# Final stage: splitting the work of combining the two expert results for the first part after the expert loop (Scalar weighting, GpSimd and Vector adds)

A Trainium2 kernel in raw Bass, reviewed for correctness before it was run.

## The reference

~~~python
import numpy as np
import jax
import jax.numpy as jnp
def _softmax(x, axis=-1):
    return jax.nn.softmax(x, axis=axis)
def _gelu(x):
    return jax.nn.gelu(x, approximate=True)
def _silu(x):
    return jax.nn.silu(x)
def _sigmoid(x):
    return jax.nn.sigmoid(x)
def _layernorm(x, axis=-1, eps=1e-05):
    m = jnp.mean(x, axis=axis, keepdims=True)
    v = jnp.var(x, axis=axis, keepdims=True)
    return (x - m) / jnp.sqrt(v + eps)
def _scatter_add(tgt, idx, src, axis=0):
    return tgt.at[idx].add(src)
def _segment_sum(src, seg, n):
    return jax.ops.segment_sum(src, seg, n)
kernel_name = 'mk_sandwich_d1_jaxref_r8_592bdd'
def setup_inputs(seed: int=0):
    np.random.seed(seed)
    _w = jnp.asarray
    def _L0_attn_setup():
        import jax, jax.numpy as jnp
        import numpy as np
        import math
        D_MODEL = 128
        LN_EPS = 1e-05
        def _layer_norm(x):
            mu = jnp.mean(x, axis=-1, keepdims=True)
            var = jnp.var(x, axis=-1, keepdims=True)
            return (x - mu) * jax.lax.rsqrt(var + LN_EPS)
        key = jax.random.key(seed)
        ks = jax.random.split(key, 5)
        B, S, D = (4, 256, D_MODEL)
        scale = 1.0 / math.sqrt(D)
        x = jax.random.normal(ks[0], (B, S, D), dtype=jnp.float32)
        Wq = jax.random.normal(ks[1], (D, D), dtype=jnp.float32) * scale
        Wk = jax.random.normal(ks[2], (D, D), dtype=jnp.float32) * scale
        Wv = jax.random.normal(ks[3], (D, D), dtype=jnp.float32) * scale
        Wo = jax.random.normal(ks[4], (D, D), dtype=jnp.float32) * scale
        b = jnp.zeros((D,), dtype=jnp.float32)
        layerscale = 0.0001 * jnp.ones((D,), dtype=jnp.float32)
        return {'x': x, 'Wq': Wq, 'bq': b, 'Wk': Wk, 'bk': b, 'Wv': Wv, 'bv': b, 'Wo': Wo, 'bo': b, 'layerscale': layerscale}
    _L0_attn_in = _L0_attn_setup()
    def _L0_ffn_setup():
        import jax, jax.numpy as jnp
        import numpy as np
        B, S, H, E, K, I = (4, 256, 128, 8, 2, 512)
        GATE_EPS = 1e-06
        LN_EPS = 1e-05
        key = jax.random.key(seed)
        k0, k1, k2, k3 = jax.random.split(key, 4)
        x = jax.random.normal(k0, (B, S, H), jnp.float32)
        gate_w = jax.random.normal(k1, (E, H), jnp.float32) * np.float32(np.sqrt(2.0 / (H + E)))
        expert_bias = jnp.zeros((E,), jnp.float32)
        w_up = jax.random.normal(k2, (E, I, H), jnp.float32) * np.float32(np.sqrt(2.0 / (H + I)))
        w_down = jax.random.normal(k3, (E, H, I), jnp.float32) * np.float32(np.sqrt(2.0 / (H + I)))
        return {'x': x, 'gate_w': gate_w, 'expert_bias': expert_bias, 'w_up': w_up, 'w_down': w_down}
    _L0_ffn_in = _L0_ffn_setup()
    _d = {'L0_attn_x': _L0_attn_in['x'], 'L0_attn_Wq': _L0_attn_in['Wq'], 'L0_attn_bq': _L0_attn_in['bq'], 'L0_attn_Wk': _L0_attn_in['Wk'], 'L0_attn_bk': _L0_attn_in['bk'], 'L0_attn_Wv': _L0_attn_in['Wv'], 'L0_attn_bv': _L0_attn_in['bv'], 'L0_attn_Wo': _L0_attn_in['Wo'], 'L0_attn_bo': _L0_attn_in['bo'], 'L0_attn_layerscale': _L0_attn_in['layerscale'], 'L0_ffn_gate_w': _L0_ffn_in['gate_w'], 'L0_ffn_expert_bias': _L0_ffn_in['expert_bias'], 'L0_ffn_w_up': _L0_ffn_in['w_up'], 'L0_ffn_w_down': _L0_ffn_in['w_down']}
    _x0 = _d['L0_attn_x']
    _d['L0_attn_x'] = jax.random.normal(jax.random.fold_in(jax.random.key(seed), 1), (4, 1024, 128), dtype=_x0.dtype)
    del _x0
    return _d
def reference(L0_attn_x, L0_attn_Wq, L0_attn_bq, L0_attn_Wk, L0_attn_bk, L0_attn_Wv, L0_attn_bv, L0_attn_Wo, L0_attn_bo, L0_attn_layerscale, L0_ffn_gate_w, L0_ffn_expert_bias, L0_ffn_w_up, L0_ffn_w_down):
    def _L0_attn_ref(x, Wq, bq, Wk, bk, Wv, bv, Wo, bo, layerscale):
        import jax, jax.numpy as jnp
        import numpy as np
        import math
        D_MODEL = 128
        LN_EPS = 1e-05
        def _layer_norm(x):
            mu = jnp.mean(x, axis=-1, keepdims=True)
            var = jnp.var(x, axis=-1, keepdims=True)
            return (x - mu) * jax.lax.rsqrt(var + LN_EPS)
        B, S, D = x.shape
        q = jnp.einsum('bsd,ed->bse', x, Wq) + bq
        k = jnp.einsum('bsd,ed->bse', x, Wk) + bk
        v = jnp.einsum('bsd,ed->bse', x, Wv) + bv
        qn = _layer_norm(q)
        kn = _layer_norm(k)
        scores = jnp.einsum('bse,bte->bst', qn, kn) / jnp.sqrt(jnp.float32(D))
        attn = jax.nn.sigmoid(scores - jnp.log(jnp.float32(S)))
        out = jnp.einsum('bst,bte->bse', attn, v)
        proj = jnp.einsum('bsd,ed->bse', out, Wo) + bo
        return proj * layerscale
    def _L0_ffn_ref(x, gate_w, expert_bias, w_up, w_down):
        import jax, jax.numpy as jnp
        import numpy as np
        B, S, H, E, K, I = (4, 256, 128, 8, 2, 512)
        GATE_EPS = 1e-06
        LN_EPS = 1e-05
        logits = jnp.einsum('bsh,eh->bse', x, gate_w) + expert_bias
        weights = jax.nn.softmax(logits, axis=-1)
        top_w, top_i = jax.lax.top_k(weights, K)
        top_w = top_w / (jnp.sum(top_w, axis=-1, keepdims=True) + GATE_EPS)
        sparse_w = jnp.sum(jax.nn.one_hot(top_i, E, dtype=weights.dtype) * top_w[..., None], axis=-2)
        out = jnp.zeros_like(x)
        for e in range(E):
            h = jax.nn.gelu(jnp.einsum('bsh,ih->bsi', x, w_up[e]), approximate=False)
            y = jnp.einsum('bsi,hi->bsh', h, w_down[e])
            out = out + sparse_w[..., e:e + 1] * y
        mu = jnp.mean(out, axis=-1, keepdims=True)
        var = jnp.mean(jnp.square(out - mu), axis=-1, keepdims=True)
        out = (out - mu) * jax.lax.rsqrt(var + LN_EPS)
        return out + x
    x = L0_attn_x
    x = x + _layernorm(_L0_attn_ref(_layernorm(x, axis=-1), L0_attn_Wq, L0_attn_bq, L0_attn_Wk, L0_attn_bk, L0_attn_Wv, L0_attn_bv, L0_attn_Wo, L0_attn_bo, L0_attn_layerscale), axis=-1)
    x = x + _layernorm(_L0_ffn_ref(_layernorm(x, axis=-1), L0_ffn_gate_w, L0_ffn_expert_bias, L0_ffn_w_up, L0_ffn_w_down), axis=-1)
    return x
_drawn_inputs = setup_inputs
def setup_inputs(seed=0):
    import zlib
    import numpy as np
    out = dict(_drawn_inputs(seed))
    spreads = {'L0_attn_bq': (0.0, 0.8),
     'L0_attn_bk': (0.0, 0.8),
     'L0_attn_bv': (0.0, 0.344),
     'L0_attn_bo': (0.0, 0.615),
     'L0_attn_layerscale': (9.999999747378752e-05, 0.6),
     'L0_ffn_expert_bias': (0.0, 0.1)}
    factors = {'L0_attn_Wq': 3.2, 'L0_attn_Wk': 3.131, 'L0_attn_Wv': 3.313, 'L0_attn_Wo': 2.683}
    for name, (base, spread) in spreads.items():
        noise = np.random.default_rng([zlib.crc32(name.encode()), seed]).standard_normal(out[name].shape)
        drawn = base * np.exp(spread * noise) if base else spread * noise
        out[name] = jnp.asarray(drawn.astype(out[name].dtype))
    for name, factor in factors.items():
        out[name] = (out[name] * factor).astype(out[name].dtype)
    return out
~~~

## The kernel before

This version passed the check below.

Parts that the change does not touch are left out, as marked.

~~~python
from contextlib import ExitStack
import numpy as np
import concourse.bass as bass
from concourse import mybir
F32 = mybir.dt.float32
F32R = mybir.dt.float32r
I32 = mybir.dt.int32
U32 = mybir.dt.uint32
ALU = mybir.AluOpType
ACT = mybir.ActivationFunctionType
AX = mybir.AxisListType
P = 128
LN_EPS = 1e-5
GATE_EPS = 1e-6
class Count:
    def __init__(self, sem):
        self.sem, self.n = sem, 0
    def up(self, ins):
        self.n += 1
        ins.then_inc(self.sem, 1)
    def settle(self, eng, ins):
        self.up(ins)
        eng.wait_ge(self.sem, self.n)
def build_program(nc, x, Wq, bq, Wk, bk, Wv, bv, Wo, bo, layerscale, gate_w, expert_bias, w_up, w_down, out):
    B, S, D = x.shape
    E, I, _ = w_up.shape
    assert D == P and S % 512 == 0 and I == 512
    BT = S // P
    NT = B * BT
    HALVES = 2
    HT = NT // HALVES
    HB = B // HALVES
    TOPK = 2
    FT = (HT * P * TOPK + E * (P - 1)) // P
    TILES = HALVES * FT
    STEPS = TILES + 3
    UNROLL = 4
    PEEL = 21
    LOOP = (FT - 6 - PEEL) // UNROLL - 1
    AFTER = PEEL + UNROLL * LOOP
    BESIDE = FT + 8
    LATE = AFTER - 3
    ROUTED_AT = 16
    ROWS_AT = 1
    PACK = UNROLL + 3
    IC = I // P
    QG = S // 512
    GT = 512 // P
    LOG_S = float(np.log(np.float32(S)))
    K_SCALE = float(1.0 / np.sqrt(np.float32(D)))
    REC = D + 2
    xs = [nc.dram_tensor(f"sorted_x{h}", [FT * P, REC], F32, kind="Internal").ap() for h in range(HALVES)]
    zs_dram = [nc.dram_tensor(f"results{h}", [TOPK * (HT + FT) * P, D], F32, kind="Internal").ap() for h in range(HALVES)]
    x_t = x.rearrange("b (t p) d -> p (b t) d", p=P)
    out_t = out.rearrange("b (t p) d -> p (b t) d", p=P)
    with ExitStack() as ctx:
        def sb(name, shape, dt=F32):
            return ctx.enter_context(nc.sbuf_tensor(name, shape, dt))
        def sem(name):
            return ctx.enter_context(nc.semaphore(name))
        X = sb("X", [P, NT, D])
# ... lines 62 to 89 left out
        QK = sb("QK", [P, BT, 2, P])
        V = sb("V", [P, 2, BT, D])
# ... lines 92 to 96 left out
        L = sb("L", [P, NT, E])
# ... lines 98 to 104 left out
        std_f = sb("std_f", [P, BT])
        r_qkp = sb("r_qkp", [P, 3, BT])
        nv, ntm = (sb(n, [P, 3 * BT]) for n in ("newton_v", "newton_t"))
        desc = sb("desc", [P, E])
        seg = sb("seg", [P, E * HT])
        thr = sb("thr", [P, HT])
        tix = sb("tix", [P, FT])
        m1 = sb("m1", [P, HT])
        m2 = sb("m2", [P, HT])
        kk = sb("kk", [P, HT])
        oh = [sb(f"oh{k}", [P, HT, E]) for k in range(TOPK)]
        ra = sb("ra", [P, HT, E])
        rb = sb("rb", [P, HT, E])
        ED = sb("ED", [P, HT, E + 1])
        zs = sb("zs", [P, HT])
        chosen = sb("chosen", [P, HT, E])
        incl = sb("incl", [P, E, HT])
        tot = sb("tot", [P, E, HT])
        gtt = sb("gtt", [P, E, HT])
        ntile = sb("ntile", [P, E])
        endt = sb("endt", [P, E])
        base = sb("base", [P, E])
        ext = sb("ext", [P, FT, E])
        exf = sb("exf", [P, FT])
        exp_packed = sb("exp_packed", [P, FT])
        experts = sb("experts", [P, HALVES, FT], I32)
        gates = sb("gates", [P, HALVES, TOPK, HT])
        slots_f = sb("slots_f", [P, HT])
        slots = sb("slots", [P, HALVES, TOPK, HT], U32)
        tile_first = sb("tile_first", [P, HALVES, FT])
        goes_to = sb("goes_to", [P, FT, 2])
        rows_f = sb("rows_f", [P, FT])
        rows = sb("rows", [P, HALVES, FT], U32)
        xin = sb("xin", [P, 4, D])
        xT_hi = sb("xT_hi", [P, 2, P], F32R)
        xT_lo = sb("xT_lo", [P, 2, P], F32R)
        hid = probs[:, 0, :].rearrange("p (a i) -> p a i", a=2)
        hT_hi = kT_hi[:, 0, :].rearrange("p (a i) -> p a i", a=2)
        hT_lo = kT_lo[:, 0, :].rearrange("p (a i) -> p a i", a=2)
        yo = sb("yo", [P, 4, D])
        yo_late = QK[:, :, :, :].rearrange("p t a d -> p (t a) d")
        FP = BT // 2
        PARTS = NT // FP
        v_flat = V[:, :, :, :].rearrange("p a t d -> p (a t d)").rearrange("p (t k d) -> p t k d", k=TOPK, d=D)
        two = [buf[:, a * FP:(a + 1) * FP, :, :] for buf in (QK, v_flat) for a in range(2)]
        fo = [proj[:, a * FP:(a + 1) * FP, :] for a in range(2)]
        oT_flat = oT[:, :].rearrange("p (t d) -> p t d", d=D)
        xn2T_flat = xn2T[:, :].rearrange("p (t d) -> p t d", d=D)
        fz = [buf[:, a * FP:(a + 1) * FP, :] for buf in (oT_flat, xn2T_flat) for a in range(2)]
        psS = ctx.enter_context(nc.psum_tensor("psS", [P, 2, S], F32))
        psO = ctx.enter_context(nc.psum_tensor("psO", [P, S], F32))
        psW = ctx.enter_context(nc.psum_tensor("psW", [P, 2, 512], F32))
        psU = psS[:, 0, :].rearrange("p (a n) -> p a n", a=2)
        psH = psS[:, 1, :].rearrange("p (a n) -> p a n", a=2)
        psX = psO[:, 0:P]
        psY = psO[:, 512:512 + 2 * D]
        x_loaded = [sem(f"x_loaded{b}") for b in range(B)]
        w_loaded = sem("w_loaded")
        row_loaded = sem("row_loaded")
        gate_loaded = sem("gate_loaded")
        scale_loaded = sem("scale_loaded")
        squares = sem("squares")
        up_loaded = [sem(f"up_loaded{i}") for i in range(2)]
        dn_loaded = [sem(f"dn_loaded{i}") for i in range(2)]
        cleared = sem("cleared")
        consts = sem("consts")
        weights_ready = sem("weights_ready")
        step_done = sem("step_done")
        act_drained = sem("act_drained")
        dve_drained = sem("dve_drained")
        scores_done = sem("scores_done")
        probs_ready = sem("probs_ready")
        pv_done = sem("pv_done")
        oT_ready = sem("oT_ready")
        qk_std = sem("qk_std")
        n_std = sem("n_std")
        qs_ready = sem("qs_ready")
        xn2_ready = sem("xn2_ready")
        exp_in = sem("exp_in")
        exp_out = sem("exp_out")
        chosen_ready = sem("chosen_ready")
        routed = sem("routed")
        experts_ready = sem("experts_ready")
        scattered = [sem(f"scattered{h}") for h in range(HALVES)]
        xin_loaded = [sem(f"xin_loaded{i}") for i in range(4)]
        xT_done = sem("xT_done")
        xhi_ready = sem("xhi_ready")
# ... lines 192 to 202 left out
        late_scattered = sem("late_scattered")
        z_loaded = [sem(f"z_loaded{q}") for q in range(PARTS)]
        weighted = sem("weighted")
        mixed = sem("mixed")
        f_var = sem("f_var")
        f_root = sem("f_root")
# ... lines 209 to 211 left out
        final_ready = sem("final_ready")
        stored = [sem(f"stored{q}") for q in range(PARTS)]
        s_dve, s_pool = sem("dve_own"), sem("pool_own")
        def front(b):
# ... lines 216 to 221 left out
        def weights_of(J):
            b, j = divmod(J, BT)
            n = {0: 0, 1: 1, 5: 2, 6: 3}.get(j)
            return [] if n is None else [("wu" if n % 2 == 0 else "wd", 2 * b + n // 2, 0)]
        def own_work(b):
            later = int(b == B - 1)
            return {2 + later: [("std_qkp", b + 1)], 3 + later: [("scale_q", b + 1), ("residual", b - 1)], 4 + later: [("stats_n", b - 1)],
                    6 + later - int(b == HB): [("norm_n", b - 1)]}
        CHOOSE = ("choose_first", "choose_second", "choose_both")
        SLOTS = ("expert_bases", "tokens_places", "token_slots", "tile_experts", "pack_experts", "gates")
# ... lines 232 to 237 left out
        NJ = B * BT
        for J in range(NJ):
            b, j = divmod(J, BT)
            plan.append(("scores", J, None))
            if b > 0 and not (b == B - 1 and j == BT - 1):
                plan += [("step", J, st) for st in back(b - 1).get(j, [])]
            if b + 1 < B:
                plan += [("step", J, st) for st in front(b + 1).get(j, [])]
            plan += [("step", J, st) for st in weights_of(J)]
            plan += [("own", w, None) for w in own_work(b).get(j, [])]
            if j == BT - 1 and b + 2 < B:
                plan += [("step", J, ("xT", b + 2, g)) for g in range(QG)] + [("own", ("stats_x", b + 2), None)]
            if j == BT - 2 and b == HB:
                plan += [("own", (w, 0), None) for w in CHOOSE]
            if j == BT - 1 and b == HB:
                plan += [("step", J, ("rt", 0, 0))] + [("own", (w, 0), None) for w in SLOTS[:3]]
            if j == 0 and b == HB + 1:
                plan += [("own", (w, 0), None) for w in SLOTS[3:]]
            if J > 0:
                plan.append(("pv", J - 1, None))
            if j == 0 and b + 1 < B:
                plan += [("step", J, ("qkv", b + 1, t)) for t in range(3)]
        plan.append(("pv", NJ - 1, None))
        plan += [("step", NJ, s) for s in back(B - 2)[BT - 1]]
        plan += [("step", NJ, s) for s in (("pj", B - 1, 0), ("pj", B - 1, 1))]
        LAST = tuple(f"last_{n}" for n in range(10))
# ... lines 264 to 272 left out
        final_beside = {}
        for q in range(PARTS // 2):
            for n, kinds in {-3: ["mix a"], -2: ["mix b"], 0: ["stat"], 1: ["std a"], 2: ["std b"], 3: ["add"], 4: ["stat2"], 5: ["std2 a"],
                             6: ["std2 b"], 7: ["norm2 a"], 8: ["norm2 b"]}.items():
                final_beside.setdefault(BESIDE + 8 * q + n, []).extend([(kind, q) for kind in kinds])
        final_after = [("mix a", PARTS // 2), ("mix b", PARTS // 2)]
        for c in range(PARTS // 2, PARTS + 1):
            final_after += [(kind, q) for kind, q in (("mix a", c + 1), ("mix b", c + 1), ("add", c - 1)) if PARTS // 2 <= q < PARTS]
            final_after.append(("both_std", c))
            if PARTS // 2 <= c - 1 < PARTS:
                final_after += [("norm2 a", c - 1), ("norm2 b", c - 1)]
        READERS = {"wa": "A", "gt": "V", "wv": "A", "wb": "A", "wc": "A", "xT": "A", "qkv": "V", "qT": "AV", "kT": "AV", "pj": "V",
# ... lines 285 to 298 left out
        def outputs(t):
            return yo_late[:, t - LATE, :] if late(t) else yo[:, t % 4, :]
        def ring_uses(t):
            return len([u for u in range(t % 4, t, 4) if not late(u)])
        def columns_of_round(c):
            return (0 if c < PARTS else FP), (2 * FP if c > PARTS // 2 else FP)
        def r_first(q):
            return r_f[:, q % 2, :, 0:FP]
        def r_second(q):
            return r_f[:, (q + 1) % 2, :, FP:2 * FP]
        block = ctx.enter_context(nc.Block())
        @block.sync
        def _(sp):
# ... lines 312 to 331 left out
            def load_results(q):
                h = q * FP // HT
                if q * FP % HT == 0:
                    sp.wait_ge(late_scattered, 16 * (FT - LATE))
                    for t in (range(LATE - 4, LATE) if h == 0 else range(TILES - 4, TILES)):
                        sp.wait_ge(y_scattered[t % 4], 16 * (ring_uses(t) + 1))
                if q >= 4:
                    sp.wait_ge(mixed, q - 3)
                t = q * FP % HT
                src = zs_dram[h][TOPK * t * P:TOPK * (t + FP) * P, :].rearrange("(t p k) d -> p t k d", p=P, k=TOPK)
                sp.dma_start(two[q % 4], src).then_inc(z_loaded[q], 16)
            def store_final(q):
                sp.wait_ge(final_ready, q + 1)
                sp.dma_start(out_t[:, q * FP:(q + 1) * FP, :], fz[q % 4]).then_inc(stored[q], 16)
            def load(t, k=0):
                h, i = divmod(t, FT)
                if i == 0:
                    sp.wait_ge(scattered[h], 16 * HT * TOPK)
                if t >= UNROLL:
                    sp.wait_ge(xT_done, UNROLL * k + t - UNROLL + 1)
                sp.dma_start(xin[:, t % 4, :], xs[h][bass.ds(UNROLL * P * k + i * P, P), 0:D]).then_inc(xin_loaded[t % 4], 16)
                if i == 3 and t < PEEL or i == 3 and h > 0:
                    if h > 0:
                        sp.wait_ge(rows_found, h)
# ... lines 356 to 361 left out
            for t in range(AFTER, STEPS):
                if t + 6 < TILES:
                    load(t + 6)
                if t == FT + 3:
                    for q in range(PARTS // 2):
                        load_results(q)
                for kind, q in final_beside.get(t - 1, []):
                    if kind == "norm2 b":
                        store_final(q)
            for q in range(PARTS // 2, PARTS):
                load_results(q)
            for q in range(PARTS // 2, PARTS):
                store_final(q)
            for q in range(PARTS):
                sp.wait_ge(stored[q], 16)
        @block.gpsimd
        def _(pool):
# ... lines 379 to 383 left out
            own.settle(pool, pool.memset(no_token[:, :, :], 0.0))
            pool.iota(no_token[:, 0, D:D + 1], pattern=[[0, 1]], base=TOPK * HT * P, channel_multiplier=TOPK,
                      allow_small_or_imprecise_dtypes=True).then_inc(consts, 1)
            own.settle(pool, pool.memset(ones[:, :], 1.0))
# ... lines 388 to 393 left out
            pool.memset(seg[:, :], 1.0)
            own.settle(pool, pool.iota(tix[:, :], pattern=[[1, FT]], base=0, channel_multiplier=0, allow_small_or_imprecise_dtypes=True))
            own.settle(pool, pool.tensor_scalar(thr[:, :], tix[:, 0:HT], float(P), None, ALU.mult))
            pool.memset(seg[:, :].rearrange("p (e t) -> p e t", t=HT)[:, :, 0:1], 0.0).then_inc(consts, 1)
            own.settle(pool, pool.iota(slots_f[:, :], pattern=[[TOPK * P, HT]], base=0, channel_multiplier=TOPK,
                                       allow_small_or_imprecise_dtypes=True))
            for h in range(HALVES):
                own.up(pool.tensor_copy(rec[:, h * HT:(h + 1) * HT, D:D + 1], slots_f[:, :].unsqueeze(2)))
            pool.wait_ge(own.sem, own.n)
            pool.engine_nop().then_inc(consts, 1)
            def scatter(h, t):
                for c in range(TOPK):
                    pool.indirect_dma_start(xs[h][:, :], bass.IndirectOffsetOnAxis(ap=slots[:, h, c, t:t + 1], axis=0),
                                            rec[:, h * HT + t, :], None).then_inc(scattered[h], 16)
            def scatter_y(h, i):
                t = h * FT + i
                pool.wait_ge(yo_ready, t + 1)
                pool.indirect_dma_start(zs_dram[h][:, :], bass.IndirectOffsetOnAxis(ap=rows[:, h, i:i + 1], axis=0),
                                        outputs(t), None).then_inc(late_scattered if late(t) else y_scattered[t % 4], 16)
            pool.wait_ge(cleared, 16 * HALVES)
            pool.wait_ge(xn2_ready, QG * HB)
            pool.wait_ge(routed, 1)
            for t in range(HT):
                scatter(0, t)
            pool.wait_ge(rows_found, 1)
            turn = ROUTED_AT - 3
            done = 0
            for i in range(LATE):
                if i == turn:
                    pool.wait_ge(xn2_ready, QG * B)
                    pool.wait_ge(routed, HALVES)
                if i >= turn:
                    for t in range(done, min(HT, 2 + (i - turn))):
                        scatter(1, t)
                        done = t + 1
                scatter_y(0, i)
            for t in range(done, HT):
                scatter(1, t)
            for i in range(LATE, FT):
                scatter_y(0, i)
            pool.wait_ge(rows_found, 2)
            def final_piece(kind, q):
                T0, fin = q * FP, fz[q % 4]
                if kind == "mix b":
                    pool.wait_ge(weighted, q + 1)
                    if q >= 2:
                        pool.wait_ge(f_added, q - 1)
                    pool.tensor_tensor(fo[q % 2], two[q % 4][:, :, 0, :], two[q % 4][:, :, 1, :], ALU.add).then_inc(mixed, 1)
                elif kind == "norm2 b":
                    pool.wait_ge(f_norm2, q + 1)
                    pool.tensor_tensor(fin, fin, X[:, T0:T0 + FP, :], ALU.add).then_inc(final_ready, 1)
            for i in range(FT):
                scatter_y(1, i)
                for piece in final_beside.get(FT + i + 3, []):
                    final_piece(*piece)
            for piece in final_after:
                final_piece(*piece)
        @block.scalar
        def _(act):
            def act_step(s):
                kind, b, g = s
                W = bank(s)
                if kind == "qkv" and b == 0:
                    act.wait_ge(dve_drained, dve_at[s])
                    for a, unused in enumerate((proj[:, g, :], oT[:, g * P:(g + 1) * P])):
                        ins = act.activation(unused, QK[:, g, a, :], ACT.Square, accum_out=ss[:, a, g:g + 1])
                    ins.then_inc(squares, 1)
                if "A" not in READERS[kind]:
                    return
                act.wait_ge(step_done, number[s] + 1)
                cols = slice(g * 512, (g + 1) * 512)
                if kind == "wa":
                    act.activation(w_half[:, 0:2 * P], W[:, 0:2 * P], ACT.Copy)
                    act.activation(w_o[:, :], W[:, 2 * P:3 * P], ACT.Copy).then_inc(act_drained, 1)
                elif kind == "wv":
                    act.activation(w_half[:, 2 * P:3 * P], W[:, 0:P], ACT.Copy).then_inc(act_drained, 1)
                elif kind == "wb":
                    act.activation(b_row[:, :, :].rearrange("p a d -> p (a d)"), W[:, 0:4 * P], ACT.Copy).then_inc(act_drained, 1)
                elif kind == "wc":
                    act.activation(w_qkv[:, :], W[:, 0:3 * P], ACT.Copy).then_inc(act_drained, 1)
                elif kind == "xT":
                    act.activation(xT[:, cols], W, ACT.Copy).then_inc(act_drained, 1)
                elif kind == "qT":
                    act.activation(qT_hi[:, b % 2, cols], W, ACT.Copy).then_inc(act_drained, 1)
                elif kind == "kT":
                    act.activation(kT_hi[:, b % 2, cols], W, ACT.Copy).then_inc(act_drained, 1)
                elif kind == "nT":
                    act.activation(xn2T[:, cols], W, ACT.Copy).then_inc(act_drained, 1)
                elif kind == "wu":
                    act.activation(wup_hi[:, b * I:(b + 1) * I], W, ACT.Copy).then_inc(act_drained, 1)
                elif kind == "wd":
                    act.activation(wdn_parts(b)[:, :, 0, :], W.rearrange("p (c h) -> p c h", h=D), ACT.Copy).then_inc(act_drained, 1)
            EXP_AT = "gates"
            def route_exp(h):
                act.wait_ge(exp_in, h + 1)
                act.activation(ED[:, :, :], ED[:, :, :], ACT.Exp).then_inc(exp_out, 1)
            def own_work_of_act(name, b):
                if name == "scale_q" and b < B:
                    act.wait_ge(qk_std, b + 1)
                    for t in range(BT):
                        ins = act.activation(QK[:, t, 0, :], QK[:, t, 0, :], ACT.Copy, scale=r_qkp[:, 0, t:t + 1])
                        if t % GT == GT - 1:
                            ins.then_inc(qs_ready, 1)
                elif name == "norm_n" and b >= 0 or name in LAST[-2:]:
                    act.wait_ge(n_std, b + 1)
                    half = BT // 2
                    for t in {"norm_n": range(BT), LAST[-2]: range(half), LAST[-1]: range(half, BT)}[name]:
                        ins = act.activation(XN2[:, b * BT + t, :], X[:, b * BT + t, :], ACT.Identity, bias=r_nx[:, 1, t:t + 1],
                                             scale=r_nx[:, 0, t:t + 1])
                        if t % GT == GT - 1:
                            ins.then_inc(xn2_ready, 1)
            def expert_step(t, k=0):
                k4 = UNROLL * k
                if 0 <= t < TILES:
                    act.wait_ge(up_done, k4 + t + 1)
                    act.activation(hid[:, t % 2, :], psU[:, t % 2, :], ACT.Gelu).then_inc(hid_ready, 1)
                if t + 2 < TILES:
                    act.wait_ge(xT_done, k4 + t + 3)
                    act.activation(xT_hi[:, t % 2, :], psX, ACT.Copy).then_inc(xhi_ready, 1)
                if 0 <= t - 1 < TILES:
                    act.wait_ge(hT_done, k4 + t)
                    act.activation(hT_hi[:, (t - 1) % 2, :], psH[:, (t - 1) % 2, :], ACT.Copy).then_inc(hhi_ready, 1)
            def final_piece(kind, q):
                h, T0 = q * FP // HT, q * FP % HT
                half = range(FP // 2) if kind[-1] == "a" else range(FP // 2, FP)
                if kind in ("mix a", "mix b"):
                    act.wait_ge(z_loaded[q], 16)
                    for t in half:
                        for c in range(TOPK):
                            z = two[q % 4][:, t, c, :]
                            ins = act.activation(z, z, ACT.Copy, scale=gates[:, h, c, T0 + t:T0 + t + 1])
                    if kind == "mix b":
                        ins.then_inc(weighted, 1)
                elif kind in ("norm2 a", "norm2 b"):
                    act.wait_ge(f_std2, q + 1)
                    r = r_second(q)
                    for t in half:
                        ins = act.activation(fz[q % 4][:, t, :], fz[q % 4][:, t, :], ACT.Identity, bias=r[:, 1, t:t + 1], scale=r[:, 0, t:t + 1])
                    if kind == "norm2 b":
                        ins.then_inc(f_norm2, 1)
                elif kind == "both_std":
                    act.wait_ge(f_var, q - PARTS // 2 + 1)
                    lo, hi = columns_of_round(q)
                    act.activation(std_f[:, lo:hi], mv[:, lo:hi, 1], ACT.Sqrt, bias=eps[:, 0:1]).then_inc(f_root, 1)
            for what, J, s in plan:
                if what == "own":
                    if J[0] == EXP_AT:
                        route_exp(J[1])
                    else:
                        own_work_of_act(*J)
                elif what == "scores":
                    b, j = divmod(J, BT)
                    if J == 0:
                        act.wait_ge(consts, 4)
                    act.wait_ge(scores_done, J + 1)
                    if J >= 2:
                        act.wait_ge(pv_done, J - 1)
                    act.activation(probs[:, J % 2, :], psS[:, J % 2, :], ACT.Sigmoid, bias=neg_log_s[:, 0:1],
                                   scale=r_k[:, b % 2, j:j + 1]).then_inc(probs_ready, 1)
                elif what == "pv":
                    if J % BT == BT - 1:
                        act.wait_ge(pv_done, J + 1)
                        if J // BT > 0:
                            act.wait_ge(step_done, number[("pj", J // BT - 1, 1)] + 1)
                        act.activation(oT[:, :], psO[:, :], ACT.Copy).then_inc(oT_ready, 1)
                elif what == "expert":
                    if J == 0:
                        expert_step(-2)
                        expert_step(-1)
                    expert_step(J)
                else:
                    act_step(s)
            with act.Fori(0, LOOP) as k:
# ... lines 567 to 575 left out
        def _(pe):
# ... lines 577 to 581 left out
            def pe_step(s):
                kind, b, g = s
                W = bank(s)
# ... lines 585 to 619 left out
                elif kind in ("qT", "kT"):
                    if kind == "qT":
                        pe.wait_ge(qs_ready, QG * b + g + 1)
                    else:
                        pe.wait_ge(dve_drained, dve_at[("qkv", b, BT - 1)])
                    for t in range(GT):
# ... lines 626 to 666 left out
            def pv(J):
                b, j = divmod(J, BT)
                pe.wait_ge(probs_ready, J + 1)
                if j == 0 and b > 0:
                    pe.wait_ge(oT_ready, b)
                for g in range(QG):
# ... lines 673 to 713 left out
            def straight_step(t):
                for tile in (t - 3, t):
                    if 0 <= tile < TILES and tile not in known:
                        h, i = divmod(tile, FT)
                        if i == 0:
# ... lines 719 to 747 left out
        def _(dve):
# ... lines 749 to 777 left out
            def own_work_of_dve(name, b):
                if name == "stats_x":
                    dve.wait_ge(x_loaded[b], 16)
                    stats_of(X[:, b * BT:(b + 1) * BT, :], BT, at=BT)
                    std_of_stats(r_nx[:, :, BT:2 * BT], BT, 2 * BT)
                elif name == "stats_n" and b >= 0:
                    stats_of(X[:, b * BT:(b + 1) * BT, :], BT)
                    if b > 0:
# ... lines 786 to 788 left out
                elif name == "std_qkp":
                    if 1 < b <= B:
                        dve.wait_ge(qs_ready, QG * b)
                    if b == 0:
                        dve.wait_ge(squares, BT)
                    lo, hi = (0 if b < B else 2), (3 if b >= 2 else 2)
                    r, v = (a[:, lo:hi, :].rearrange("p a t -> p (a t)") for a in (r_qkp, ss))
                    rsqrt(r, v, 1.0 / D, (hi - lo) * BT)
# ... lines 797 to 801 left out
                elif name == "residual" and b >= 0:
                    for t in range(BT):
                        T = b * BT + t
# ... lines 805 to 832 left out
            def dve_step(s):
                kind, b, g = s
                W = bank(s)
# ... lines 836 to 843 left out
                elif kind == "qkv":
                    if g == 0 and b == 0:
                        dve.wait_ge(act_drained, act_at[("wb", 0, 0)])
                    if g == 0 and b > 0:
                        dve.wait_ge(step_done, number[("qT", b - 1, 1)] + 1)
                        if b >= 2:
# ... lines 850 to 855 left out
                    dve.wait_ge(dve_drained, dve_at[s])
                    for a in range(2) if b > 0 else []:
                        ins = dve.tensor_tensor_reduce(out=scrap[:, a, :], in0=QK[:, g, a, :], in1=QK[:, g, a, :], scale=1.0, scalar=0.0,
                                                       op0=ALU.mult, op1=ALU.add, accum_out=ss[:, a, g:g + 1])
# ... lines 860 to 904 left out
            def route(name, h):
# ... lines 906 to 933 left out
                elif name == "token_slots":
                    for k in range(TOPK):
                        own.settle(dve, dve.tensor_tensor(rb[:, :, :], ra[:, :, :], oh[k][:, :, :], ALU.mult))
                        own.settle(dve, dve.tensor_reduce(slots_f[:, :], rb[:, :, :], AX.X, ALU.add))
# ... lines 938 to 945 left out
                elif name == "pack_experts":
# ... lines 947 to 951 left out
                    dve.engine_nop().then_inc(experts_ready, 1)
                elif name == "gates":
                    dve.wait_ge(exp_out, h + 1)
                    own.settle(dve, dve.tensor_reduce(zs[:, :], ED[:, :, 0:E], AX.X, ALU.add))
                    own.settle(dve, dve.tensor_scalar(zs[:, :], zs[:, :], GATE_EPS, 1.0, ALU.mult, ALU.add))
                    own.settle(dve, dve.tensor_tensor(zs[:, :], zs[:, :], ED[:, :, E], ALU.add))
                    own.settle(dve, dve.reciprocal(gates[:, h, 0, :], zs[:, :]))
                    own.settle(dve, dve.tensor_tensor(gates[:, h, 1, :], gates[:, h, 0, :], ED[:, :, E], ALU.mult))
            def expert_step(t, k=0):
                k4 = UNROLL * k
# ... lines 962 to 964 left out
                if 0 <= t - 3:
                    dve.wait_ge(down_done, k4 + t - 2)
                    if t - 3 >= 4 and not late(t - 3):
                        dve.wait_ge(y_scattered[(t - 3) % 4], 16 * k + 16 * ring_uses(t - 3))
                    dve.tensor_reduce(outputs(t - 3), psY.rearrange("p (a d) -> p d a", a=2), AX.X, ALU.add).then_inc(yo_ready, 1)
                if 0 <= t - 1 < TILES:
                    par = (t - 1) % 2
                    dve.wait_ge(hhi_ready, k4 + t)
                    dve.tensor_tensor(hT_lo[:, par, :], psH[:, par, :], hT_hi[:, par, :].bitcast(F32), ALU.subtract).then_inc(hlo_ready, 1)
            def find_rows(h):
                dve.wait_ge(goes_loaded, 16 * (h + 1))
                own.settle(dve, dve.tensor_tensor(rows_f[:, :], goes_to[:, :, 1], tile_first[:, h, :], ALU.not_equal))
                own.settle(dve, dve.tensor_tensor(rows_f[:, :], rows_f[:, :], goes_to[:, :, 0], ALU.add))
                own.settle(dve, dve.scalar_tensor_tensor(out=goes_to[:, :, 1], in0=goes_to[:, :, 1], scalar=0.0, in1=tix[:, :],
                                                         op0=ALU.is_equal, op1=ALU.mult))
                own.settle(dve, dve.scalar_tensor_tensor(out=rows[:, h, :], in0=goes_to[:, :, 1], scalar=float(TOPK * P), in1=rows_f[:, :],
                                                         op0=ALU.mult, op1=ALU.add))
                dve.engine_nop().then_inc(rows_found, 1)
            def final_piece(kind, q):
                h, T0 = q * FP // HT, q * FP % HT
                half = PARTS // 2
                if kind == "stat":
                    dve.wait_ge(mixed, q + 1)
                    stats_of(fo[q % 2], FP)
                elif kind == "add":
                    if q >= 4:
                        dve.wait_ge(stored[q - 4], 16)
                    for t in range(FP):
                        ins = dve.scalar_tensor_tensor(out=fz[q % 4][:, t, :], in0=fo[q % 2][:, t, :], scalar=r_first(q)[:, 0, t:t + 1],
                                                       in1=XN2[:, q * FP + t, :], op0=ALU.mult, op1=ALU.add)
                    ins.then_inc(f_added, 1)
                elif kind == "stat2":
                    dve.wait_ge(f_added, q + 1)
                    stats_of(fz[q % 4], FP, at=FP)
                elif kind == "std a":
                    rsqrt_start(r_first(q)[:, 0, :], mv[:, 0:FP, 1], 1.0, FP)
                elif kind == "std b":
                    end_of_std(r_first(q), 0, FP)
                elif kind == "std2 a":
                    if q >= 2:
                        dve.wait_ge(f_norm2, q - 1)
                    rsqrt_start(r_second(q)[:, 0, :], mv[:, FP:2 * FP, 1], 1.0, FP)
                elif kind == "std2 b":
                    end_of_std(r_second(q), FP, 2 * FP)
                    dve.engine_nop().then_inc(f_std2, 1)
                elif kind == "both_std":
                    lo, hi = columns_of_round(q)
                    if q < PARTS:
                        dve.wait_ge(mixed, q + 1)
                        for t in range(FP):
                            ins = dve.bn_stats(bst[:, t, :], fo[q % 2][:, t, :])
                    if q > half:
                        dve.wait_ge(f_added, q)
                        for t in range(FP):
                            ins = dve.bn_stats(bst[:, FP + t, :], fz[(q - 1) % 4][:, t, :])
                    own.settle(dve, ins)
                    for t in range(lo, hi):
                        ins = dve.bn_aggr(mv[:, t, :], bst[:, t, :])
                    own.settle(dve, ins)
                    dve.engine_nop().then_inc(f_var, 1)
                    r, v, t = r_f[:, q % 2, :, lo:hi], nv[:, lo:hi], ntm[:, lo:hi]
                    own.settle(dve, dve.tensor_scalar(v, mv[:, lo:hi, 1], LN_EPS, -0.5, ALU.add, ALU.mult))
                    if q > half:
                        dve.wait_ge(f_norm2, q - 2)
                    dve.wait_ge(f_root, q - half + 1)
                    own.settle(dve, dve.reciprocal(r[:, 0, :], std_f[:, lo:hi]))
                    own.settle(dve, dve.tensor_tensor(t, r[:, 0, :], r[:, 0, :], ALU.mult))
                    own.settle(dve, dve.tensor_tensor(t, t, v, ALU.mult))
                    own.settle(dve, dve.scalar_tensor_tensor(out=r[:, 0, :], in0=t, scalar=1.5, in1=r[:, 0, :], op0=ALU.add, op1=ALU.mult))
                    own.settle(dve, dve.scalar_tensor_tensor(out=r[:, 1, :], in0=mv[:, lo:hi, 0], scalar=-1.0, in1=r[:, 0, :],
                                                             op0=ALU.mult, op1=ALU.mult))
                    if q > half:
                        dve.engine_nop().then_inc(f_std2, 1)
            centre_weights()
            for what, J, s in plan:
                if what == "own" and J[0] in LAST:
                    last_batch(LAST.index(J[0]))
                elif what == "own":
                    (route if J[0] in CHOOSE + SLOTS else own_work_of_dve)(*J)
                elif what in ("step", "setup"):
                    dve_step(s)
                elif what == "expert":
                    if J == 0:
                        expert_step(-2)
                        expert_step(-1)
                    expert_step(J)
                    if J == ROWS_AT:
                        find_rows(0)
            with dve.Fori(0, LOOP) as k:
                for u in range(UNROLL):
                    expert_step(PEEL + u, k)
# ... lines 1056 to 1063 left out
_INS = ['L0_attn_x', 'L0_attn_Wq', 'L0_attn_bq', 'L0_attn_Wk', 'L0_attn_bk', 'L0_attn_Wv', 'L0_attn_bv', 'L0_attn_Wo',
        'L0_attn_bo', 'L0_attn_layerscale', 'L0_ffn_gate_w', 'L0_ffn_expert_bias', 'L0_ffn_w_up', 'L0_ffn_w_down']
def kernel(**inputs):
# ... lines 1067 to 1072 left out
    for name in _INS:
        a = _np.ascontiguousarray(inputs[name])
        arrays[f"in_{name}_dram"] = a
        args.append(nc.dram_tensor(f"in_{name}_dram", a.shape, _mybir.dt.from_np(a.dtype), kind="ExternalInput").ap())
    shape = inputs['L0_attn_x'].shape
    args.append(nc.dram_tensor("out_0_dram", shape, _mybir.dt.float32, kind="ExternalOutput").ap())
# ... lines 1079 to 1082 left out
~~~

## The change

After the last expert tile, the first remaining part waits on a serial chain: Scalar weights both expert results, then GpSimd adds them, then Vector starts the statistics. For that one part (`DVE_ADDS = PARTS // 2`) Scalar now weights only the first result. Vector folds the second gate and the add into one `scalar_tensor_tensor` per token column. This halves Scalar's work for the part and removes the slower GpSimd add from the critical path, while all other parts keep the old split.

~~~diff
--- before.py
+++ after.py
@@ -144,8 +144,9 @@
         yo = sb("yo", [P, 4, D])
         yo_late = QK[:, :, :, :].rearrange("p t a d -> p (t a) d")
         FP = BT // 2
         PARTS = NT // FP
+        DVE_ADDS = PARTS // 2
         v_flat = V[:, :, :, :].rearrange("p a t d -> p (a t d)").rearrange("p (t k d) -> p t k d", k=TOPK, d=D)
         two = [buf[:, a * FP:(a + 1) * FP, :, :] for buf in (QK, v_flat) for a in range(2)]
         fo = [proj[:, a * FP:(a + 1) * FP, :] for a in range(2)]
         oT_flat = oT[:, :].rearrange("p (t d) -> p t d", d=D)
@@ -433,9 +434,9 @@
                 scatter_y(0, i)
             pool.wait_ge(rows_found, 2)
             def final_piece(kind, q):
                 T0, fin = q * FP, fz[q % 4]
-                if kind == "mix b":
+                if kind == "mix b" and q != DVE_ADDS:
                     pool.wait_ge(weighted, q + 1)
                     if q >= 2:
                         pool.wait_ge(f_added, q - 1)
                     pool.tensor_tensor(fo[q % 2], two[q % 4][:, :, 0, :], two[q % 4][:, :, 1, :], ALU.add).then_inc(mixed, 1)
@@ -518,9 +519,9 @@
                 half = range(FP // 2) if kind[-1] == "a" else range(FP // 2, FP)
                 if kind in ("mix a", "mix b"):
                     act.wait_ge(z_loaded[q], 16)
                     for t in half:
-                        for c in range(TOPK):
+                        for c in range(TOPK if q != DVE_ADDS else 1):
                             z = two[q % 4][:, t, c, :]
                             ins = act.activation(z, z, ACT.Copy, scale=gates[:, h, c, T0 + t:T0 + t + 1])
                     if kind == "mix b":
                         ins.then_inc(weighted, 1)
@@ -1008,8 +1009,16 @@
                     end_of_std(r_second(q), FP, 2 * FP)
                     dve.engine_nop().then_inc(f_std2, 1)
                 elif kind == "both_std":
                     lo, hi = columns_of_round(q)
+                    if q == DVE_ADDS:
+                        dve.wait_ge(weighted, q + 1)
+                        dve.wait_ge(mixed, q)
+                        for t in range(FP):
+                            ins = dve.scalar_tensor_tensor(out=fo[q % 2][:, t, :], in0=two[q % 4][:, t, 1, :],
+                                                           scalar=gates[:, h, 1, T0 + t:T0 + t + 1], in1=two[q % 4][:, t, 0, :],
+                                                           op0=ALU.mult, op1=ALU.add)
+                        ins.then_inc(mixed, 1)
                     if q < PARTS:
                         dve.wait_ge(mixed, q + 1)
                         for t in range(FP):
                             ins = dve.bn_stats(bst[:, t, :], fo[q % 2][:, t, :])
~~~

## The check

The check is the build for the chip, then a run in the instruction-level simulator with its race detector on. The run must end, and the outputs must be finite and agree with the reference within bounds. The ways it can end:

A. it passes
B. a data race: two accesses to the same memory (SBUF, PSUM or DRAM) that nothing orders, a PSUM bank conflict among them
C. a semaphore race: a wait that different increments can meet, or an increment or clear that is not ordered with a wait and can change what the wait sees
D. deadlock or hang: instructions wait on each other for ever, whether the build finds the cycle, the simulator stops, or the run times out
E. NaN or inf turns up in an output or on the way
F. wrong values: finite, but they differ from the reference by more than the check allows
G. a read of memory that was never written or still holds another tile's data, or an access out of bounds
H. the build refuses the kernel: no space, an operand or instruction that the hardware rules do not allow, or a check of the builder such as low-precision accumulation
I. the chip stops the program with an error

## The review, before the run

Sizes: BT=8, NT=32, HT=16, FT=39, FP=4, PARTS=8, so `DVE_ADDS` is 4. `final_after` begins mix 4, mix 5, both_std 4, and then mix 6, add 4, both_std 5. Part 4 is therefore the only one affected.

**Semaphore `mixed` (highest risk).** Before the change, GpSimd made all eight increments in program order, so value q+1 always meant that part q was summed. Now GpSimd makes four (parts 0 to 3), Vector makes one for part 4, and GpSimd makes three more (parts 5 to 7). The total is still 8, but the order has to be checked.

- The new `dve.wait_ge(mixed, q)`, with q=4, puts Vector's increment after GpSimd's first four. `stat` for part 3 had already waited for the same value.
- The other side is open. GpSimd skips ("mix b", 4) entirely and goes to ("mix b", 5). There it waits for `weighted` ≥ 6 and, through `pool.wait_ge(f_added, q - 1)`, for `f_added` ≥ 4.
- `weighted` reaches 6 from Scalar alone. Scalar runs mix 4 and mix 5 back to back before its own both_std 4, and it needs only `z_loaded[4]` and `z_loaded[5]`. SP issues `load_results(5)` on `mixed` ≥ 2.
- `f_added` reaches 4 from Vector's add 3, which precedes both_std 4 in Vector's program.
- Neither wait depends on Vector's new add, so GpSimd's increment for part 5 and Vector's for part 4 are unordered.

The next wait in Vector's both_std 4 is `dve.wait_ge(mixed, q + 1)`, that is ≥ 5. Four ordered increments plus either of the two unordered ones can meet it. If GpSimd's arrives first, `bn_stats` on `fo[0]` may start while the last `scalar_tensor_tensor` is still writing. The Trainium skill's Vector engine page says the drain does not make a same-engine read after write safe, so this wait is needed.

Likely timing hides the problem: Vector does four short instructions after `weighted`=5, while Scalar needs eight activations to reach 6. Values would probably be right in a run, but the order is not guaranteed and a race detector should object. This wait deserves the least trust.

**Other waits on `mixed`.** SP's `q - 3` asks for at most 4, so only the first four increments matter. both_std 5 asks for 6, which needs both unordered increments. Values 7 and 8 follow GpSimd's program order. These are sound.

**`fo[0]`.** GpSimd's earlier write (part 2) is behind `mixed` ≥ 4. Vector's earlier reads are behind its own `f_added` waits in `stat2`. GpSimd's next write (part 6) waits for `f_added` ≥ 5, which is add 4 and comes after the new add and its statistics. Safe.

**`two[0]`.** The DMA fills it, Scalar waits on `z_loaded[4]`, scales c=0 in place and increments `weighted`. Vector waits for `weighted` ≥ 5, which also orders its raw c=1 read after the DMA. Part 4 is the last user of this slot. Safe.

**`gates`.** For q=4, h=1 and T0=0; both are set at the top of Vector's `final_piece`. The `[P, 1]` gate is fp32 and was written and settled by Vector. The range is columns 0 to 3. Safe.

**Numerics.** `z1*g1 + (z0*g0)` is the same sum, and Scalar skips exactly the c=1 scaling for part 4. No double or missing weight.

**Deadlock.** Vector waits on Scalar for `weighted` 5, and Scalar reaches it before waiting on `f_var`. GpSimd for part 5 needs only add 3. No cycle, and no total falls short.

**Build.** All operands are SBUF fp32 `[128,128]` with a pointer scalar, the form already used in `add`. No new buffer or PSUM access.

Chances: A 13%, B 9%, C 72%, D 1%, E 1%, F 2%, G 1%, H 1%, I 0%.

Forecast: C

## The result

The version failed with a semaphore race.

~~~text
SemaphoreRace: Pool (I-898) increments semaphore 164:mixed from 5 to 6 and is not ordered after DVE (I-9155)'s wait for it >= 5, which can be met by DVE (I-9153) (incremented it to 5) and also by this update: on hardware the wait may pass after either.
~~~

## The repair

A later version passed the same check. Against the failing version:

~~~diff
--- before.py
+++ after.py
@@ -1011,21 +1011,22 @@
                 elif kind == "both_std":
                     lo, hi = columns_of_round(q)
                     if q == DVE_ADDS:
                         dve.wait_ge(weighted, q + 1)
                         dve.wait_ge(mixed, q)
                         for t in range(FP):
                             ins = dve.scalar_tensor_tensor(out=fo[q % 2][:, t, :], in0=two[q % 4][:, t, 1, :],
                                                            scalar=gates[:, h, 1, T0 + t:T0 + t + 1], in1=two[q % 4][:, t, 0, :],
                                                            op0=ALU.mult, op1=ALU.add)
-                        ins.then_inc(mixed, 1)
+                        own.settle(dve, ins)
+                    elif q < PARTS:
+                        dve.wait_ge(mixed, q)
                     if q < PARTS:
-                        dve.wait_ge(mixed, q + 1)
                         for t in range(FP):
                             ins = dve.bn_stats(bst[:, t, :], fo[q % 2][:, t, :])
                     if q > half:
                         dve.wait_ge(f_added, q)
                         for t in range(FP):
                             ins = dve.bn_stats(bst[:, FP + t, :], fz[(q - 1) % 4][:, t, :])
                     own.settle(dve, ins)
                     for t in range(lo, hi):
                         ins = dve.bn_aggr(mv[:, t, :], bst[:, t, :])
~~~

## Why

**The fault.** Before the change only GpSimd raised `mixed`, once per part and in program order. A wait for q+1 therefore meant that part q had been summed. The change gives part 4 (`DVE_ADDS = PARTS // 2`, PARTS = 8) to Vector. GpSimd skips it with `if kind == "mix b" and q != DVE_ADDS:`, and Vector raises the same semaphore with `ins.then_inc(mixed, 1)`.

**Code order.** `final_after` lists mix 4, then mix 5, and only then `both_std` 4.
- GpSimd skips mix b 4 and comes to mix b 5. There it waits for `weighted` ≥ 6 and, by `pool.wait_ge(f_added, q - 1)`, for `f_added` ≥ 4.
- `weighted` reaches 6 from Scalar alone. Scalar's mix 5 needs `z_loaded[5]`, whose load waits for `mixed` ≥ 2.
- `f_added` reaches 4 at add 3, which Vector runs before `both_std` 4.

So no wait places GpSimd's add for part 5 after Vector's add for part 4, or after Vector's next wait.

**The arithmetic.** Parts 0 to 3 bring `mixed` to 4, and the new `dve.wait_ge(mixed, q)` orders Vector behind them. Two increments are then unordered: Vector's for part 4 and GpSimd's for part 5. Vector's `dve.wait_ge(mixed, q + 1)`, with q = 4, asks for 5, and either increment can supply it.

The tool's message says this. Pool I-898 moves `mixed` from 5 to 6. Six increments, one of them Vector's, make it GpSimd's fifth, which is part 5 after parts 0 to 3. In the recorded order DVE I-9153 had raised the count to 5 first, so the wait was met by the intended increment. The other order remained open.

The wait has a purpose: it holds `bn_stats` on `fo[0]` until the last `scalar_tensor_tensor` has written. If GpSimd's increment met it, that protection would be gone.

**The repair.**
- `own.settle(dve, ins)` replaces `ins.then_inc(mixed, 1)`. Part 4 is now produced and read by Vector alone, and the wait between the two uses Vector's own count. `mixed` has one writer again, in program order.
- Removing the shared `dve.wait_ge(mixed, q + 1)` removes the ambiguous wait for 5 in part 4.
- `elif q < PARTS: dve.wait_ge(mixed, q)` is the matching renumbering. `mixed` now gets seven increments, all of them GpSimd's: parts 5, 6 and 7 are counts 5, 6 and 7. Had q + 1 stayed, part 7 would wait for 8 and never get it (not run).

This is a cure, not a silencing of the check. Each value of `mixed` can be reached in only one way, and the write-to-read order for part 4 is enforced by a count that no other engine's part supplies. The later version passed the same check.

The kept `dve.wait_ge(weighted, q + 1)` and `dve.wait_ge(mixed, q)` in the part 4 branch are unchanged, and neither was the ambiguous wait. SP's waits on `mixed` ask for at most 4 and needed no change.

**Not settled.** The failing run does not show whether the outputs would have matched the reference, or how close the two increments were in time. The line that creates Vector's `own` is left out; `Count.settle` and the semaphore name `dve_own` support reading it as Vector's own counter.

## On a chip

It could do harm, because the tool's message says that on hardware the wait may pass after either increment; a `bn_stats` could then start with no wait showing that the `scalar_tensor_tensor` that writes its column of `fo[0]` has landed, and statistics of stale data would be finite but wrong. That a Vector read right behind a Vector write can be stale without a semaphore is measured in the Trainium skill's Vector engine page (VectorE: DVE Perf Modes). The same page found that one intervening Vector instruction removes the staleness, and here three stand between each `scalar_tensor_tensor` and the `bn_stats` that reads its column, so that measurement does not show harm for this code. By the code, GpSimd's increment comes only after eight more Scalar activations and its own add, against four Vector instructions, so the bad order looks unlikely; no chip run is shown.

## The review in hindsight

The review was right in letter and cause. The deciding step was to ask what GpSimd waits for once it skips ("mix b", 4): it traced `weighted` ≥ 6 to Scalar alone and `f_added` ≥ 4 to add 3, and concluded "Neither wait depends on Vector's new add". It then put numbers on the wait: "Four ordered increments plus either of the two unordered ones can meet it." That is the tool's message almost term for term, with I-898 as GpSimd's part 5 increment.

It also kept two questions apart. It judged that timing would favour Vector and that "Values would probably be right in a run", and did not take that as order. The message bears out the timing in the simulator, since Vector's increment came first, from 4 to 5.

It checked the other waits on `mixed`, SP's `q - 3` and part 5's wait for 6, and rightly set them aside.

## What to carry to other kernels

When a change moves one item of a counted series to another engine, and that engine raises the same semaphore, the semaphore has two writers, and a count may no longer say which item is done. For each wait, list every increment that could bring the count to its value, and look for an order (a wait, say) that puts the unwanted ones behind it or behind the increments that it counts; likely timing is no such order. If the item is now produced and consumed on one engine, and no other engine waits for its count (to refill its buffer, say), that engine's own semaphore can serve for it; then renumber the remaining waits on the shared one, so that each asks for the count at which its own item is done and none asks for more than the new total.
